# A change to a kernel

A Trainium2 kernel in raw Bass. Each change is traced through the code before it is run; then its result is given, and at the end why.

## The inputs

From the reference program:

~~~python
kernel_name = 'mk_gnn_preln_d4_gnn_r8_c2b613'
~~~

The reference program's inputs, by name, type and shape:

~~~text
x: float32 [1250, 512]
src: int32 [20000]
dst: int32 [20000]
edge_type_2: int32 [20000]
edge_weight: float32 [20000]
node_vec: float32 [1250]
L0_gnn_basis1: float32 [30, 512, 512]
L0_gnn_att1: float32 [2, 30]
L0_gnn_gate_w1: float32 [2, 512, 1]
L0_gnn_root1: float32 [512, 512]
L0_gnn_bias1: float32 [512]
L0_gnn_basis2: float32 [30, 512, 512]
L0_gnn_att2: float32 [2, 30]
L0_gnn_gate_w2: float32 [2, 512, 1]
L0_gnn_root2: float32 [512, 512]
L0_gnn_bias2: float32 [512]
L1_gnn_W0_1: float32 [512, 512]
L1_gnn_W1_1: float32 [512, 512]
L1_gnn_b1: float32 [512]
L1_gnn_W0_2: float32 [512, 512]
L1_gnn_W1_2: float32 [512, 512]
L1_gnn_b2: float32 [512]
L2_gnn_Ws_self: float32 [3, 512, 512]
L2_gnn_Ws_neigh: float32 [3, 512, 512]
L2_gnn_bs: float32 [3, 512]
L3_gnn_W: float32 [4, 512, 128]
L3_gnn_a: float32 [4, 256]
~~~

## The kernel

This version passes the check below. Parts that the changes do not touch are left out, as marked.

~~~python
from contextlib import ExitStack
import numpy as np
import concourse.bass as bass
from concourse import mybir
F32 = mybir.dt.float32
F32R = mybir.dt.float32r
BF16 = mybir.dt.bfloat16
I32 = mybir.dt.int32
U8 = mybir.dt.uint8
ALU = mybir.AluOpType
ACT = mybir.ActivationFunctionType
AX = mybir.AxisListType
NODES, H, EDGES, HEADS, LAT = 1250, 512, 20000, 4, 128
P = 125
NT = NODES // P
# ... lines 16 to 22 left out
PW = 2 * P
# ... lines 24 to 29 left out
BASES = 30
# ... lines 31 to 34 left out
SLOPE = 0.2
RGCN0, RGCN1, CONV0, CONV1, SAGE0, SAGE1, SAGE2, GAT = range(8)
# ... lines 37 to 45 left out
def z_before(l):
    return NT * sum(rels(m) for m in range(l))
def layer_of_z(q):
    return next(l for l in range(GAT + 1) if q < z_before(l + 1))
def splits_before(l):
    return NT * sum(rels(m) for m in range(l) if not is_conv(m))
def rest_tiles_before(l):
    return NT * sum(not is_conv(m) for m in range(l))
def rest_before(l):
    return NT * sum(rels(m) for m in range(l) if not is_conv(m))
def loads_before(l):
    return sum(7 if m == RGCN0 else 4 if m in (RGCN1, GAT) else 3 for m in range(l))
# ... lines 58 to 66 left out
def build(nc, a, out):
    ctx = ExitStack()
    with ctx:
        def sb(name, shape, dt=F32):
            return ctx.enter_context(nc.sbuf_tensor(name, shape, dt))
        def sem(name):
            return ctx.enter_context(nc.semaphore(name))
# ... lines 74 to 81 left out
        x_d = scratch("x_resid", [3, NODES, H], F32)
        hin_d = scratch("conv_in", [NODES, H], F32)
        rows_d = scratch("gat_rows", [8, NODES], F32)
        Z_AT, T_AT, SELF_AT, WTS_AT, WORK_AT, SUM_AT, RING_AT, HT_AT, BIAS_AT, END = (
            0, 20480, 26736, 31856, 38000, 41072, 45168, 50168, 51168, 52192)
        arena_at = -(-nc.sbuf_base // 32) * 32
        arena = sb("arena", [128, END])
# ... lines 89 to 92 left out
        wts_flat = arena[:, WTS_AT:WTS_AT + 3 * KT * H]
# ... lines 94 to 99 left out
        bias = arena[:, BIAS_AT:BIAS_AT + 2 * H].rearrange("p (n f) -> p n f", n=2)
# ... lines 101 to 104 left out
        rest_slab = nc.alloc_sbuf_tensor_at("rest_slab", [P, NODES], F32, offset=arena_at + 4 * (WTS_AT + KT * H))
# ... lines 106 to 149 left out
        raw_rows = arena[0:P, RING_AT + 2864:RING_AT + 2864 + 5 * PW].rearrange("p (v n c) -> p v n c", v=5, n=2)
        raw_count = arena[0:P, RING_AT + 4114:RING_AT + 4239].bitcast(BF16).rearrange("p (n c) -> p n c", n=2)
        raw_wbf = arena[0:P, RING_AT + 4240:RING_AT + 4320].bitcast(BF16)
        raw_wrest = arena[0:P, RING_AT + 4320:RING_AT + 4480]
        zfull = arena[:, 0:NT * H].rearrange("p (k f) -> p k f", k=NT)
        adjacency = arena[0:P, 5120:17620].rearrange("p (t n) -> p t n", t=NT)
        sums = arena[0:P, SUM_AT:SUM_AT + 6250].bitcast(BF16).rearrange("p (k n) -> p k n", k=NT)
        z_sage = rounded("z_sage", [128, 2, NT, H], 0)
        counts = rounded("counts", [128, NT, NODES], 10240)
        total = sums
        hh = arena[:, 0:NT * HEADS * (LAT + 1)].rearrange("p (t h f) -> p t h f", t=NT, h=HEADS)
# ... lines 161 to 172 stand in the diff
        prod = arena[:, T_AT + 3072:T_AT + 4096].rearrange("p (n f) -> p n f", n=2)
# ... lines 174 to 180 stand in the diff
        iota_c = sb("iota_c", [128, 128], BF16)
        table = sb("table", [128, 2, TILE_CHUNKS, 4])
        node_bf = sb("node_bf", [128, 2, NT // 2, 2, 4], BF16)
        coef_bf = sb("coef_bf", [128, 2, NT // 2, 5, 4], BF16)
        weight_rest = sb("weight_rest", [128, 2, NT // 2, 4])
        att = sb("att", [128, 2, 2 * BASES])
        gate_w = sb("gate_w", [128, 2, KT, 2])
        gates = sb("gates", [128, 2, 2])
        score_w = sb("score_w", [128, KT, 8])
        top = sb("top", [128, HEADS, NT])
        far = sb("far", [128, 1])
# ... lines 192 to 199 left out
        ps = ctx.enter_context(nc.psum_tensor("ps", [128, 8, 512], F32))
# ... lines 201 to 258 left out
        zact_mm = sem("zact_mm")
        zact_out = sem("zact_out")
# ... lines 261 to 266 left out
        x_stored = [sem(f"x_stored{n}") for n in range(2)]
# ... lines 268 to 280 left out
        score_row = sem("score_row")
        columns_ready = sem("columns_ready")
        score_copied = sem("score_copied")
        adrow_mm = sem("adrow_mm")
        adrow_ready = sem("adrow_ready")
        headrow_mm = sem("headrow_mm")
        headrow_ready = sem("headrow_ready")
        masked = sem("masked")
        top_ready = sem("top_ready")
        top_transposed = sem("top_transposed")
        top_row = sem("top_row")
# ... lines 292 to 300 stand in the diff
        head_out = sem("head_out")
        stored = sem("stored")
        def basis2_buffer(n):
            n = n % 4 if n < SUMS_EARLY else n % 2
            return basis2_near[:, n] if n < 2 else basis2_far[:, n]
        def hT_tile(g):
            l, t = divmod(g, NT)
            if l == RGCN1:
                return wts_flat[:, KT * P * t:KT * P * (t + 1)].rearrange("p (k c) -> p k c", k=KT) if t < 8 else hT[:, t - 8]
            if l == GAT:
                at = 22740 + KT * P * t if t < 7 else 47322 + KT * P * (t - 7)
                return arena[:, at:at + KT * P].rearrange("p (k c) -> p k c", k=KT)
            return hT[:, g % 2]
# ... lines 314 to 323 stand in the diff
            return eng.value_load(overflow[0:1, 0:1], min_val=0, max_val=1)
        def rows(ap2d, t):
            return ap2d[t * P:(t + 1) * P, :]
        def agg_before(l):
            return NT * l
        def wait_tiles(eng, n):
            if n <= NT * GAT:
                eng.wait_ge(zvec_mm, n)
            else:
                eng.wait_ge(zact_mm, z_before(GAT) + n - NT * GAT)
        def wait_z_empty(eng, q):
            l = layer_of_z(q)
            if is_conv(l) or l == GAT:
                eng.wait_ge(zact_out, q + 1)
            else:
                eng.wait_ge(split_done, splits_before(l) + q - z_before(l) + 1)
        MOST_ROWS = 120
        @block.sync
        def _(sp):
# ... lines 343 to 347 left out
            def load_basis2(n):
                b, kh = divmod(n, 2)
# ... lines 350 to 354 left out
            for n in range(NBAS):
                kh, m = divmod(n, BASES)
                j, q = divmod(m, 2)
# ... lines 358 to 383 left out
            def load_rests(l):
                wait_tiles(sp, NT * (l + 1))
                for n in range(NT * rels(l)):
                    t, r = divmod(n, rels(l))
# ... lines 388 to 403 left out
            sp.wait_ge(hin_stored, 16 * NT)
            for n in range(2):
                half = slice(5 * n, 5 * n + 5)
                move(adjacency[:, half].rearrange("p t n -> p (t n)"), weight_d[:, 25 * n:25 * n + 25, :].rearrange("p m c -> p (m c)"), adjacency_in)
            with sp.If(general != 0):
                sp.wait_ge(agg_mm, agg_before(SAGE0))
                for k in range(NT):
                    if k:
                        sp.wait_ge(degree_used, k)
                    sp.dma_start(rest_slab[:, :].rearrange("p (m c) -> p m c", c=PW), total_d[:, 5 * k:5 * k + 5, :]).then_inc(degree_in, 16)
                sp.wait_ge(degree_used, NT)
# ... lines 415 to 429 stand in the diff
                        sp.wait_ge(attn, i)
                    k = i % NT
                    sp.dma_start(total_row.rearrange("p (m c) -> p m c", c=PW), total_d[:, 5 * k:5 * k + 5, :]).then_inc(total_in, 16)
                    if i % NT == TOP_ROWS_AT + 3 and 1 <= i // NT < HEADS - 1:
                        load_head_rows(i // NT + 1)
                for h in range(HEADS):
                    store_head(h)
            with sp.Else():
                store_head(0)
                load_head_rows(2)
                store_head(1)
                load_head_rows(3)
                store_head(2)
                store_head(3)
            sp.wait_ge(stored, 32 * HEADS)
        @block.gpsimd
        def _(pool):
            pool.dma_start(att[:, 0, :], a["L0_gnn_att1"].rearrange("r b -> (r b)").partition_broadcast(128)).then_inc(att_in, 16)
            pool.dma_start(att[:, 1, :], a["L0_gnn_att2"].rearrange("r b -> (r b)").partition_broadcast(128)).then_inc(att_in, 16)
            pool.memset(ident[:, :], 0.0).then_inc(pool_step, 1)
            pool.memset(tri, 1.0).then_inc(pool_step, 1)
            pool.memset(ones_f, 1.0).then_inc(const_ready, 1)
            pool.memset(eps[:, :], LN_EPS).then_inc(const_ready, 1)
            pool.memset(far[:, :], FAR).then_inc(const_ready, 1)
            pool.iota(iota_c[:, :], [[1, 128]], base=0, channel_multiplier=0,
                      allow_small_or_imprecise_dtypes=True).then_inc(const_ready, 1)
# ... lines 456 to 459 left out
            pool.affine_select(out=ident[:, :], in_=ident[:, :], compare_op=ALU.not_equal, fill=1.0,
                               base=0, pattern=[[-1, 128]], channel_multiplier=1).then_inc(pool_step, 1)
            pool.wait_ge(pool_step, 4)
            pool.tensor_tensor(ident_pair, ident[:, 0:64], ident[:, 64:128], ALU.add).then_inc(const_ready, 1)
# ... lines 464 to 466 left out
            def load_layer(l):
                if l == RGCN0:
# ... lines 469 to 474 left out
                    pool.dma_start(bias[:, 0], a["L0_gnn_bias1"].partition_broadcast(128)).then_inc(weights_in, 16)
                elif l == RGCN1:
                    pool.dma_start(wts[:, 2], a["L0_gnn_root2"].rearrange("(p k) f -> p k f", p=128)).then_inc(weights_in, 16)
                    pool.dma_start(bias[:, 1], a["L0_gnn_bias2"].partition_broadcast(128)).then_inc(weights_in, 16)
# ... lines 479 to 481 left out
                elif is_conv(l):
# ... lines 483 to 485 left out
                    pool.dma_start(bias[:, l % 2], a["L1_gnn_b" + s].partition_broadcast(128)).then_inc(weights_in, 16)
                elif is_sage(l):
                    pool.dma_start(wts[:, 0], a["L2_gnn_Ws_neigh"][l - SAGE0].rearrange("(k p) f -> p k f", p=128)).then_inc(weights_in, 16)
                    pool.dma_start(wts[:, 2], a["L2_gnn_Ws_self"][l - SAGE0].rearrange("(k p) f -> p k f", p=128)).then_inc(weights_in, 16)
                    pool.dma_start(bias[:, l % 2], a["L2_gnn_bs"][l - SAGE0].partition_broadcast(128)).then_inc(weights_in, 16)
                else:
                    for hd in range(HEADS):
                        pool.dma_start(wts[:, 0, :, hd * LAT:(hd + 1) * LAT],
                                       a["L3_gnn_W"][hd].rearrange("(k p) f -> p k f", p=128)).then_inc(weights_in, 16)
            def load_x(q, src):
                if q == 0:
                    pool.wait_ge(basis2_used, NBAS)
                if q >= 2:
                    pool.wait_ge(x_ready, q - 1)
                    pool.wait_ge(x_stored[q % 2], 16 * ((q - 2) // 2 + 1))
                pool.dma_start(xin[0:P, q % 2], src).then_inc(x_in[q % 2], 16)
            load_layer(RGCN0)
            with nc.allow_non_contiguous_dma(reason="one scale per node"):
# ... lines 504 to 520 left out
            for l in LAYERS:
                wait_tiles(pool, NT * (l + 1))
                load_layer(l + 1)
                if l == CONV0:
                    pool.wait_ge(typed_summed, NT)
                    for hd in range(HEADS):
                        pool.dma_start(gat_w[:, :, hd * LAT:(hd + 1) * LAT],
                                       a["L3_gnn_W"][hd].rearrange("(k p) f -> p k f", p=128)).then_inc(a_in, 16)
                    for v in range(2):
                        pool.dma_start(a_both[:, v].rearrange("p (h f) -> p h f", h=HEADS),
                                       a["L3_gnn_a"][:, (1 - v) * LAT:(2 - v) * LAT].partition_broadcast(128)).then_inc(a_in, 16)
                if l in (RGCN1, CONV1, SAGE2):
                    blk = (RGCN1, CONV1, SAGE2).index(l)
                    if blk:
                        for n in range(2):
                            pool.wait_ge(x_stored[n], 16 * 5 * blk)
# ... lines 537 to 542 left out
                    for t in range(NT):
                        q = NT * blk + t
                        pool.wait_ge(x_ready, q + 1)
                        pool.dma_start(rows(x_d[blk], t), xin[0:P, q % 2]).then_inc(x_stored[q % 2], 16)
# ... lines 547 to 556 left out
            pool.wait_ge(x_stored[0], 16 * 15)
            pool.wait_ge(x_stored[1], 16 * 15)
            pool.wait_ge(transposed, NT * (GAT + 1))
            pool.dma_start(selfs[0:P], x_d[2].rearrange("(t p) f -> p t f", p=P)).then_inc(x3_in, 16)
            pool.wait_ge(agg_mm, agg_before(GAT))
            pool.memset(hh[:, :, :, LAT:LAT + 1], 1.0).then_inc(gat_in, 1)
        @block.tensor
        def _(pe):
# ... lines 565 to 568 left out
            def turn_fields():
                pe.wait_ge(fields_ready, 1)
                for n in range(2):
                    for v in range(4):
                        last = pe.transpose(ps[0:P, 4 + n, v * RP:(v + 1) * RP], fields[:, v, n * HALF:(n + 1) * HALF], ident[0:RP, 0:RP])
# ... lines 574 to 580 left out
            def turn_places():
                pe.wait_ge(places_ready, 1)
                pe.wait_ge(rec_ready, 1)
                for n in range(2):
                    last = pe.transpose(ps[0:P, 4 + n, 4 * RP:5 * RP], fields[:, 4, n * HALF:(n + 1) * HALF], ident[0:RP, 0:RP])
# ... lines 586 to 603 left out
            for n in range(NBAS):
                kh, m = divmod(n, BASES)
                j, q = divmod(m, 2)
# ... lines 607 to 629 left out
            def transpose_tile(l, t):
# ... lines 631 to 636 left out
                for k in range(KT):
                    last = pe.transpose(ps[:, g % 2, k * P:(k + 1) * P], h_all[0:P, t, k * 128:(k + 1) * 128], ident[0:P, 0:P])
# ... lines 639 to 653 left out
            def z_product(l, t, r=0, ks=range(KT)):
                q = z_before(l) + rels(l) * t + r
                w = w2 if l == RGCN1 else wts
                last = product(z_bank(q), l, t, lambda k: w[:, r, k, :], ks)
                if ks[-1] == KT - 1:
                    last.then_inc(zact_mm, 1)
# ... lines 660 to 683 left out
            def aggregate_tile(l, t):
# ... lines 685 to 694 left out
                elif is_rgcn(l):
# ... lines 696 to 771 left out
            def node_scores(t):
                g = NT * GAT + t
# ... lines 774 to 780 left out
            for l in LAYERS[2:]:
# ... lines 782 to 789 left out
                if is_conv(l):
                    pe.wait_ge(zact_out, z_before(l + 1))
# ... lines 792 to 796 left out
                for t in range(NT):
                    aggregate_tile(l, t)
                    if l == SAGE2 and t:
                        transpose_tile(GAT, t - 1)
                    if l == SAGE2 and t > 1:
                        node_scores(t - 2)
            transpose_tile(GAT, NT - 1)
            node_scores(NT - 2)
            node_scores(NT - 1)
            pe.wait_ge(score_row, 2)
            for t in range(NT):
                last = pe.transpose(ps[0:P, 3, 8 * t:8 * t + 8], score_rows[:, t * P:(t + 1) * P], ident[0:8, 0:8])
            last.then_inc(columns_ready, 1)
            def spread_scores(h):
                if h >= 2:
                    pe.wait_ge(adrow_ready, h - 1)
                for c in range(3):
                    nodes = slice(512 * c, min(512 * c + 512, NODES))
# ... lines 815 to 830 stand in the diff
            spread_scores(1)
            pe.wait_ge(score_copied, 1)
            pe.wait_ge(weights_in, 16 * loads_before(GAT + 1))
            for t in range(NT):
                z_product(GAT, t)
                if t == 1:
# ... lines 837 to 862 stand in the diff
                                         start=(k == 0 and t % 3 == 0), stop=(k == NT - 1), skip_group_check=True)
                    last.then_inc(attn_used, 1)
        @block.scalar
        def _(act):
            x_rows = a["x"].rearrange("(t p) f -> p t f", p=P)
            act.dma_start(first_x[0:MOST_ROWS], x_rows[0:MOST_ROWS]).then_inc(first_x_in, 16)
            act.dma_start(first_x[MOST_ROWS:P], x_rows[MOST_ROWS:P]).then_inc(first_x_in, 16)
            act.wait_ge(const_ready, 7)
            act.wait_ge(att_in, 32)
            for b in range(2):
                half = slice(64 * b, 64 * b + 64)
                last = act.activation(att_pair[half], att[half, 0, :].rearrange("p (r j b) -> p j r b", r=2, b=2)[:, :, :, b], ACT.Copy)
                last.then_inc(pairs_ready, 1)
            act.wait_ge(pairs_ready, 2)
            def gather_fields():
                act.wait_ge(fields_turned, 1)
                act.wait_ge(table_clear, 16)
                for n in range(2):
                    last = act.activation(rec.rearrange("p (c n) f -> p n f c", n=2)[:, n], ps[0:P, 4 + n, 0:4 * RP].rearrange("p (f c) -> p f c", f=4), ACT.Copy)
                last.then_inc(rec_ready, 1)
            def std(q):
                act.wait_ge(var_ready, q + 1)
                act.activation(mv[0:P, 2:3], mv[0:P, 1:2], ACT.Sqrt, bias=eps[0:P, :]).then_inc(std_ready, 1)
# ... lines 886 to 889 left out
            def empty_pair(m):
                qd, qp = divmod(m, NT // 2)
# ... lines 892 to 895 left out
                act.activation(typed[0:P, qd, :, PW * qp:PW * (qp + 1)].rearrange("p r (b c) -> p b r c", b=2),
                               both[:, :, PW:2 * PW].rearrange("p b (r c) -> p b r c", r=2), ACT.Copy)
                act.activation(stage_c[:, m % 3], both[:, :, 0:P], ACT.Copy)
                act.activation(stage_w[:, m % 3], both[:, :, P:PW], ACT.Copy).then_inc(pair_act, 1)
                if m:
                    store_pair(m - 1)
            for d in range(BASES):
# ... lines 903 to 906 left out
                if d == 18:
                    act.wait_ge(basis_used, BASES)
                    for q in range(2):
                        for r in range(2):
                            last = act.activation(wts[0:64, r, 2 * q:2 * q + 2], ps[64 * r:64 * r + 64, 2 * q:2 * q + 2, :], ACT.Copy)
                        last.then_inc(combined_act, 1)
                if d == 14:
                    act.wait_ge(first_var, 1)
                    act.activation(first_mv[:, :, 2], first_mv[:, :, 1], ACT.Sqrt, bias=eps[0:P, :]).then_inc(first_std, 1)
                if d >= 25 and d % 2 == 1:
                    empty_pair((d - 25) // 2)
                for r in range(2):
                    last = act.activation(diag[:, d % 4, 64 * r:64 * r + 64], ident_pair, ACT.Copy,
                                          scale=att_pair[:, d % (BASES // 2), r:r + 1])
# ... lines 921 to 923 left out
            for q in range(2):
                act.activation(wts[64:128, 0, 2 * q:2 * q + 2], ps[0:64, 4 - 4 * q:6 - 4 * q, :], ACT.Copy).then_inc(combined_act, 1)
            def copy_hT(l, t):
                g = NT * l + t
                act.wait_ge(transposed, g + 1)
                if g >= 2 and l not in (RGCN1, GAT):
                    wait_tiles(act, g - 1)
                act.activation(hT_tile(g).rearrange("p k c -> p (k c)"), ps[:, g % 2, 0:KT * P], ACT.Copy).then_inc(hT_ready, 1)
# ... lines 932 to 938 left out
            def high_part(l, t, r=0):
                q = z_before(l) + rels(l) * t + r
                act.wait_ge(zact_mm, q + 1)
                bank = ps[0:P, z_at(l, q), :]
                if is_rgcn(l):
                    act.activation(z_rel[0:P, t, r, 0, :], bank, ACT.Copy, scale=gates[0:P, (NT * l + t) % 2, r:r + 1]).then_inc(zact_out, 1)
                elif is_sage(l):
                    act.activation(z_sage[0:P, 0, t, :], bank, ACT.Copy).then_inc(zact_out, 1)
                elif is_conv(l):
                    act.activation(zfull[0:P, t, :], bank, ACT.Copy).then_inc(zact_out, 1)
                else:
                    act.activation(hh[0:P, t, :, 0:LAT], bank.rearrange("p (h f) -> p h f", h=HEADS), ACT.Copy).then_inc(zact_out, 1)
            def widen(g):
# ... lines 952 to 954 left out
                act.activation(wide[0:P, g % 2], typed[0:P, :, :, t * P:(t + 1) * P], ACT.Copy).then_inc(widened, 1)
# ... lines 956 to 1005 left out
            def copy_scores(n):
                act.wait_ge(score_mm, (8, NT)[n])
                if n == 0:
                    act.activation(score_rows[:, 0:8 * P].rearrange("p (n c) -> p n c", n=2), ps[0:8, 2:4, 0:4 * P], ACT.Copy).then_inc(score_row, 1)
                else:
                    act.activation(score_rows[:, 8 * P:NODES], ps[0:8, 4, 0:2 * P], ACT.Copy).then_inc(score_row, 1)
            for t in range(NT):
                std(2 * NT + t)
                if t:
                    copy_hT(GAT, t - 1)
                act.wait_ge(agg_mm, agg_before(SAGE2) + t + 1)
                act.activation(counts[0:P, t, :], counts[0:P, t, :].bitcast(F32), ACT.Relu, bias=far[0:P, :], scale=-FAR).then_inc(masked, 1)
            copy_scores(0)
            copy_hT(GAT, NT - 1)
            copy_scores(1)
# ... lines 1021 to 1032 stand in the diff
                high_part(GAT, t)
                if t == 1:
# ... lines 1035 to 1070 stand in the diff
            def step(ins):
                steps[0] += 1
                ins.then_inc(dve_step, 1)
                dve.wait_ge(dve_step, steps[0])
            dve.wait_ge(const_ready, 7)
            dve.wait_ge(edge_in, 64)
            step(dve.tensor_copy(sd, raw[:, 0:2].rearrange("p v c -> p (v c)").bitcast(I32)))
            step(dve.tensor_scalar(quo, sd, float(P), None, ALU.is_ge))
            for k in range(2, NT):
                step(dve.scalar_tensor_tensor(quo, sd, float(k * P), quo, ALU.is_ge, ALU.add))
            qs, qd = quo[:, 0:RC], quo[:, RC:2 * RC]
            dve.tensor_scalar(first_diag, ident[0:RP, 0:RP], qd[:, 0:1], None, ALU.mult).then_inc(firsts_ready, 1)
            dve.scalar_tensor_tensor(fields[:, 0:2].rearrange("p v c -> p (v c)"), quo, -float(P), sd, ALU.mult, ALU.add)
            dve.tensor_scalar(fields[:, 2, :], raw[:, 2, :].bitcast(I32), 0, None, ALU.not_equal)
            dve.tensor_copy(fields[:, 3, :], raw[:, 3, :]).then_inc(fields_ready, 1)
            dve.scalar_tensor_tensor(bucket, qd, float(NT), qs, ALU.mult, ALU.add)
            dve.memset(same_dst[:, :, 0:1], 0.0)
            dve.tensor_tensor(same_dst[:, :, 1:RC], qd[:, 1:RC].unsqueeze(1).broadcast_to([RP, NT, RC - 1]),
                              qd[:, 0:RC - 1].unsqueeze(1).broadcast_to([RP, NT, RC - 1]), ALU.is_equal)
            step(dve.tensor_tensor(tile_hot, qs.unsqueeze(1).broadcast_to([RP, NT, RC]),
                                   iota_c[0:RP, 0:NT].unsqueeze(2).broadcast_to([RP, NT, RC]), ALU.is_equal))
            hot_row, same_row, running_row = (v.rearrange("p k c -> p (k c)") for v in (tile_hot, same_dst, running))
            step(dve.tensor_tensor_scan(running_row, same_row, hot_row, 0.0, ALU.mult, ALU.add))
# ... lines 1094 to 1096 left out
            dve.scalar_tensor_tensor(later_tile, ps[0:RP, 6, 0:RP], qd[:, RC - 1:RC], tri[0:RP, 0:RP], ALU.is_lt, ALU.mult)
            dve.scalar_tensor_tensor(same_tile, ps[0:RP, 6, 0:RP], qd[:, RC - 1:RC], tri[0:RP, 0:RP], ALU.is_equal, ALU.mult).then_inc(tails_ready, 1)
            step(dve.scalar_tensor_tensor(lag, qd[:, 0:1], -8.0, part[0:RP, :], ALU.mult, ALU.add))
# ... lines 1100 to 1104 left out
            step(dve.tensor_tensor(tile_hot[:, :, 0], ps[0:RP, 6, 128:128 + NT], starts, ALU.add))
            step(dve.tensor_tensor_scan(running_row, same_row, hot_row, 0.0, ALU.mult, ALU.add))
            step(dve.tensor_copy(tile_hot[:, :, 0], starts))
            step(dve.tensor_tensor(running, running, tile_hot, ALU.mult))
            step(dve.tensor_reduce(rank, running.rearrange("p k c -> p c k"), AX.X, ALU.add))
            step(dve.tensor_scalar(drops, rank, MOST + 0.5, None, ALU.is_ge))
            dve.tensor_reduce(faults[:, 2:3], drops, AX.X, ALU.max).then_inc(faults_ready, 1)
            step(dve.tensor_scalar(high, rank, 128.5, -float(128 * CHUNKS - 1), ALU.is_ge, ALU.mult))
            step(dve.scalar_tensor_tensor(high, bucket, 2.0, high, ALU.mult, ALU.add))
            step(dve.tensor_scalar(rank, rank, -1.0, float(CHUNKS), ALU.add, ALU.mult))
            step(dve.tensor_tensor(rank, rank, high, ALU.add))
            dve.wait_ge(faults_summed, 1)
            step(dve.tensor_reduce(skipped, ps[:, 6, 256:260], AX.X, ALU.add))
            dve.tensor_scalar(overflow[:, :], skipped, 0.5, None, ALU.is_ge).then_inc(overflow_ready, 1)
            step(dve.tensor_scalar(skipped, skipped, float(SLOTS), None, ALU.mult))
            dve.tensor_scalar(fields[:, 4, :], rank, skipped[0:RP], None, ALU.add).then_inc(places_ready, 1)
            def norm_relu(q, xt, ht):
# ... lines 1122 to 1125 left out
                step(dve.tensor_scalar(ht, xt, mv[0:P, 0:1], mv[0:P, 3:4], ALU.subtract, ALU.mult))
                dve.tensor_scalar(ht, ht, 0.0, None, ALU.max).then_inc(h_ready, 1)
            def sum_basis2(n):
                b, kh = divmod(n, 2)
# ... lines 1130 to 1133 left out
                for r in range(2):
                    w = w2[:, r, 2 * kh:2 * kh + 2, :]
                    coef = att[:, 1, r * BASES + b:r * BASES + b + 1]
                    if b == 0:
                        last = dve.tensor_scalar(w, half, coef, None, ALU.mult)
                    else:
                        last = dve.scalar_tensor_tensor(w, half, coef, w, ALU.mult, ALU.add)
# ... lines 1141 to 1152 left out
            for t in range(NT):
                last = dve.tensor_scalar(first_x[0:P, t], first_x[0:P, t], first_mv[:, t, 0:1], first_mv[:, t, 3:4], ALU.subtract, ALU.mult)
# ... lines 1155 to 1164 left out
            dve.tensor_copy(iota2, iota_c[:, :].unsqueeze(2).broadcast_to([128, 128, 2]))
            def split_edges(u):
# ... lines 1167 to 1172 left out
                dve.tensor_scalar(coef[:, :, 3, :], edges[:, :, :, 2], -1.0, 1.0, ALU.mult, ALU.add)
                step(dve.tensor_copy(coef[:, :, 0, :], edges[:, :, :, 3]))
                step(dve.tensor_tensor(weight_rest[:, n], edges[:, :, :, 3], coef[:, :, 0, :], ALU.subtract))
                dve.engine_nop().then_inc(table_used, 1)
                step(dve.tensor_copy(coef[:, :, 1, :], weight_rest[:, n]))
                step(dve.tensor_tensor(coef[:, :, 2, :], weight_rest[:, n], coef[:, :, 1, :], ALU.subtract))
            def heat(m):
                u, i = divmod(m, NT // 2)
# ... lines 1181 to 1183 left out
                def spread(values, n):
                    return values.unsqueeze(2).broadcast_to([128, n, 128, 2])
                def each(v0, v1):
                    return hot[:, v0:v1].rearrange("p v b c j -> p (v b) c j")
                def again(v, n):
                    return hot[:, v].rearrange("p b c j -> p (b c j)").unsqueeze(1).broadcast_to([128, n, 512])
                if m >= 2:
                    dve.wait_ge(hot_used, m - 1)
                dve.tensor_tensor(each(0, 2), iota2.unsqueeze(1).broadcast_to([128, 4, 128, 2]), spread(nodes, 4), ALU.is_equal).then_inc(nodes_hot, 1)
                dve.wait_ge(nodes_hot, m + 1)
                dve.tensor_tensor(each(2, 5), again(1, 3), spread(coefs[:, 0:6], 6), ALU.mult)
                dve.tensor_tensor(each(5, 7), again(0, 2), spread(coefs[:, 6:10], 4), ALU.mult).then_inc(hot_ready, 1)
            def low_part(l, t, r=0):
                q = z_before(l) + rels(l) * t + r
                dve.wait_ge(zact_out, q + 1)
                bank = ps[0:P, 2 + q % 2, :]
                if is_rgcn(l):
                    ins = dve.scalar_tensor_tensor(z_rel[0:P, t, r, 1, :], bank, gates[0:P, (NT * l + t) % 2, r:r + 1],
                                                   z_rel[0:P, t, r, 0, :], ALU.mult, ALU.subtract)
# ... lines 1203 to 1205 left out
            def self_term(l, t):
# ... lines 1207 to 1209 left out
                if is_conv(l):
                    dve.scalar_tensor_tensor(selfs[0:P, t], bank, node_scale[0:P, t:t + 1], bias[0:P, l % 2, :],
                                             ALU.mult, ALU.add).then_inc(zvec_out, 1)
                else:
                    dve.tensor_tensor(selfs[0:P, t], bank, bias[0:P, l % 2, :], ALU.add).then_inc(zvec_out, 1)
# ... lines 1215 to 1245 left out
            def all_edges():
# ... lines 1247 to 1256 left out
                first(dve.tensor_scalar(tile_base, iota_c[0:P, 0:NT], float(P), None, ALU.mult))
# ... lines 1258 to 1264 left out
                dve.engine_nop().then_inc(chunk_hot, 1)
                dve.engine_nop().then_inc(chunk_used, 1)
                dve.engine_nop().then_inc(raw_pair, 1)
                with dve.Fori(0, NT) as qd:
                    with dve.Fori(0, NT // 2) as qp:
# ... lines 1270 to 1275 left out
                        for bb in range(2):
# ... lines 1277 to 1279 left out
                            with dve.Fori(0, EC) as c:
# ... lines 1281 to 1285 left out
                                for s in range(3):
                                    dve.tensor_scalar(onehots[0:P, 0, 2 + s, :], iota_c[0:P, :], dst, raw_w[:, s, bass.ds(c, 1)], ALU.is_equal, ALU.mult)
                                dve.tensor_scalar(onehots[0:P, 0, 5, :], iota_c[0:P, :], dst, raw_type[:, 1, bass.ds(c, 1)], ALU.is_equal, ALU.mult)
                                dve.tensor_scalar(onehots[0:P, 1, 0, :], iota_c[0:P, :], dst, raw_type[:, 0, bass.ds(c, 1)], ALU.is_equal, ALU.mult).then_inc(chunk_hot, 1)
# ... lines 1290 to 1292 left out
                        for v in range(3):
                            if v < 2:
                                near = typed[0:P, bass.ds(qd, 1), v, :].rearrange("p o n -> p (o n)")[:, bass.ds(qp * PW, PW)].rearrange("p (n c) -> p n c", n=2)
                                mark(dve.tensor_scalar(near, blk(v), float(MOST), None, ALU.min))
                            else:
                                near = raw_count
                                mark(dve.tensor_copy(near, blk(v)))
                            wait_marks()
                            mark(dve.tensor_tensor(raw_rows[:, (3, 4, 2)[v]], blk(v), near, ALU.subtract))
                        mark(dve.tensor_copy(raw_rows[:, 1], blk(0)))
                        wait_marks()
                        dve.tensor_tensor(raw_rows[:, 1], raw_rows[:, 1], blk(1), ALU.add)
# ... lines 1305 to 1309 left out
            def epilogue(l, t):
# ... lines 1311 to 1314 left out
                if is_sage(l):
                    ins = dve.scalar_tensor_tensor(tmp, bank, inv_deg[0:P, t:t + 1], selfs[0:P, t], ALU.mult, ALU.add)
                else:
                    ins = dve.tensor_tensor(tmp, bank, selfs[0:P, t], ALU.add)
# ... lines 1319 to 1330 left out
                if l == CONV1:
                    dve.wait_ge(hin_in[t % 2], 16 * (t // 2 + 1))
                    step(dve.scalar_tensor_tensor(tmp, tmp, 0.0, hin[0:P, t % 2], ALU.max, ALU.add))
                    step(dve.scalar_tensor_tensor(x, tmp, 0.5, x, ALU.mult, ALU.add))
                else:
                    step(dve.tensor_tensor(x, x, tmp, ALU.add))
                norm_relu(q, x, h_all[0:P, t])
                dve.engine_nop().then_inc(x_ready, 1)
            def add_rests(l):
                if is_conv(l):
                    return
                with dve.If(general != 0):
                    for t in range(NT):
                        dve.wait_ge(rest_used, rest_before(l) + (t + 1) * rels(l))
                        if is_sage(l):
                            dve.scalar_tensor_tensor(selfs[0:P, t], ps[0:P, 6, :], inv_deg[0:P, t:t + 1], selfs[0:P, t], ALU.mult, ALU.add).then_inc(rest_out, 1)
                        else:
                            dve.tensor_tensor(selfs[0:P, t], ps[0:P, 6, :], selfs[0:P, t], ALU.add).then_inc(rest_out, 1)
# ... lines 1349 to 1357 left out
            dve.engine_nop().then_inc(w2_ready, 1)
# ... lines 1359 to 1365 left out
            def score_weights(n):
                v, kp = divmod(n, 2)
                if n == 0:
                    dve.wait_ge(a_in, 96)
                step(dve.tensor_tensor(prod, gat_w[:, 2 * kp:2 * kp + 2, :], a_both[:, v:v + 1, :].broadcast_to([128, 2, H]), ALU.mult))
                step(dve.tensor_reduce(score_w[:, 2 * kp:2 * kp + 2, 4 * v:4 * v + 4], prod.rearrange("p k (h f) -> p k h f", h=HEADS), AX.X, ALU.add))
                dve.engine_nop().then_inc(score_w_ready, 1)
            dve.wait_ge(node_in, 16)
            dve.wait_ge(hin_stored, 16 * NT)
            for l in LAYERS[2:]:
                dve.wait_ge(weights_in, 16 * loads_before(l + 1))
                for t in range(NT):
# ... lines 1378 to 1382 left out
                    if l == CONV0:
                        dve.tensor_tensor_reduce(sums[:, t, :], typed[0:P, t, 0, :], typed[0:P, t, 1, :],
                                                 1.0, 0.0, ALU.add, ALU.add, inv_deg[0:P, t:t + 1]).then_inc(typed_summed, 1)
                if l == SAGE0:
                    with dve.If(general != 0):
                        for k in range(NT):
                            dve.wait_ge(degree_in, 16 * (k + 1))
                            dve.tensor_reduce(inv_deg[0:P, k:k + 1], rest_slab[:, :], AX.X, ALU.add).then_inc(degree_used, 1)
                        dve.wait_ge(degree_used, NT)
                    step(dve.tensor_scalar(inv_deg[0:P, :], inv_deg[0:P, :], 1.0, None, ALU.max))
                    step(dve.reciprocal(inv_deg[0:P, :], inv_deg[0:P, :]))
                add_rests(l)
                for t in range(NT):
                    epilogue(l, t)
# ... lines 1397 to 1403 stand in the diff
                                              1.0, NEG, ALU.subtract, ALU.max, top[0:P, h, t:t + 1]))
            def finish_tops(h):
                src = score[0:P, :, 4 + h]
                step(dve.tensor_tensor(top[0:P, h], top[0:P, h], src, ALU.add))
                step(dve.scalar_tensor_tensor(top[0:P, h], top[0:P, h], SLOPE, top[0:P, h], ALU.mult, ALU.max))
                dve.tensor_tensor(score2[0:P, h, 0], top[0:P, h], src, ALU.subtract)
                dve.scalar_tensor_tensor(score2[0:P, h, 1], src, -SLOPE, top[0:P, h], ALU.mult, ALU.add).then_inc(top_ready, 1)
            dve.wait_ge(masked, NT)
            for h in range(HEADS - 1):
                dve.wait_ge(adrow_ready, h + 1)
                for t in range(NT):
# ... lines 1415 to 1455 stand in the diff
                        finish_tops(HEADS - 1)
                finish_head(HEADS - 1)
            steps_before = steps[0]
            with dve.If(general == 0):
                attention(lambda i: total[:, i % NT, :], lambda i: None)
            with dve.Else():
                steps[0] = steps_before
                attention(lambda i: total_row, lambda i: dve.wait_ge(total_in, 16 * (i + 1)))
_INS = ["x", "src", "dst", "edge_type_2", "edge_weight", "node_vec",
        "L0_gnn_basis1", "L0_gnn_att1", "L0_gnn_gate_w1", "L0_gnn_root1", "L0_gnn_bias1",
        "L0_gnn_basis2", "L0_gnn_att2", "L0_gnn_gate_w2", "L0_gnn_root2", "L0_gnn_bias2",
        "L1_gnn_W0_1", "L1_gnn_W1_1", "L1_gnn_b1", "L1_gnn_W0_2", "L1_gnn_W1_2", "L1_gnn_b2",
        "L2_gnn_Ws_self", "L2_gnn_Ws_neigh", "L2_gnn_bs", "L3_gnn_W", "L3_gnn_a"]
def kernel(**inputs):
# ... lines 1470 to 1477 left out
    out = nc.dram_tensor("out_x", (NODES, H), F32, kind="ExternalOutput").ap()
# ... lines 1479 to 1481 left out
~~~

## The check

Each version is built for the chip and then run in the instruction-level simulator with its race detector on. The run must end, and the outputs must be finite and agree with the reference within bounds. A version can fail by a data race, a semaphore race, a deadlock, NaN or inf, wrong values, a read of memory that it has not written, or a refusal by the build. The simulator fills memory that was never written with NaN and refuses most reads of bytes that still belong to an earlier tile.

## Change 1, to the kernel above

~~~diff
--- before.py
+++ after.py
@@ -161,12 +161,11 @@
         ad_rows = nc.alloc_sbuf_tensor_at("ad_rows", [128, HEADS, NODES], F32, offset=arena_at + 4 * 5160)
         max_t = nc.alloc_sbuf_tensor_at("max_t", [P, NT, P], F32, offset=arena_at + 4 * HT_AT)
         attn_t = arena[:, 5160:7660].rearrange("p (n c) -> p n c", n=2)
-        neg_t = [arena[:, WTS_AT:WTS_AT + NODES], arena[:, 7660:7660 + NODES]]
+        scaled = arena[0:P, WTS_AT:WTS_AT + NT * LAT].rearrange("p (t f) -> p t f", t=NT)
         pos_t = arena[:, 22740:22740 + 3 * NODES].rearrange("p (n c) -> p n c", n=3)
         head_rows = [[arena[:, at:at + NODES] for at in pair] for pair in ((33904, 35154), (36404, WORK_AT))]
         score_rows = arena[0:8, 48822:48822 + NODES]
         top_rows = arena[0:2 * NT, 51418:51418 + 2 * P].rearrange("p (n c) -> p n c", n=2)
-        neg_vec = arena[0:P, 47322:47322 + NODES]
         total_row = arena[0:P, SUM_AT:SUM_AT + NODES]
         gat_w = arena[:, T_AT:T_AT + KT * H].rearrange("p (k f) -> p k f", k=KT)
         a_both = arena[:, T_AT + 2048:T_AT + 3072].rearrange("p (v f) -> p v f", v=2)
@@ -174,7 +173,7 @@
         small = work_flat[:, 2048:3072]
         rden = small[:, 64:64 + NT]
         minus_slope_dst = small[:, 128:128 + 4 * NT].rearrange("p (t v) -> p t v", v=4)
-        minus_dst = small[:, 192:192 + 4 * NT].rearrange("p (t v) -> p t v", v=4)
+        minus_rest_dst = small[:, 192:192 + 4 * NT].rearrange("p (t v) -> p t v", v=4)
         score = small[:, 256:256 + 8 * NT].rearrange("p (t v) -> p t v", v=8)
         score2 = small[:, 512:512 + 8 * NT].rearrange("p (h v t) -> p h v t", h=HEADS, v=2)
         ident = sb("ident", [128, 128])
@@ -292,9 +291,10 @@
         rows_stored = sem("rows_stored")
         headrow_in = sem("headrow_in")
         x3_in = sem("x3_in")
-        pos_ready = sem("pos_ready")
-        neg_ready = sem("neg_ready")
         below = sem("below")
+        above_zero = sem("above_zero")
+        shares_ready = sem("shares_ready")
+        head_scaled = sem("head_scaled")
         expd = sem("expd")
         attn = sem("attn")
         attn_used = sem("attn_used")
@@ -314,10 +314,8 @@
         def z_at(l, q):
             return (3 if l == GAT else 2) + q % 2
         TOP_ROWS_AT = 3
-        def vector_neg(i):
-            return i >= (HEADS - 2) * NT and i % 2 == 1
         def top_bank(h):
-            return 3 if h in (1, 2) else 7
+            return 3 if h == 2 else 7
         block = ctx.enter_context(nc.Block())
         def overflowed(eng):
             eng.wait_ge(overflow_ready, 1)
@@ -415,15 +413,20 @@
                 for l in (SAGE0, SAGE1, SAGE2):
                     load_rests(l)
             def load_head_rows(h):
-                sp.wait_ge(top_row, h - 1)
+                if h == 1:
+                    for n in range(2):
+                        sp.wait_ge(x_stored[n], 16 * 15)
+                sp.wait_ge(top_row, h)
                 sp.dma_start(rows_d.rearrange("(v h) (t c) -> h v t c", v=2, t=NT)[h], top_rows[:, h % 2, :]).then_inc(rows_stored, 16)
-                sp.wait_ge(rows_stored, 16 * (h - 1))
-                sp.wait_ge(expd, NT * (h - 1))
+                sp.wait_ge(rows_stored, 16 * h)
+                if h >= 2:
+                    sp.wait_ge(below, NT * (h - 1))
                 for v in range(2):
                     sp.dma_start(head_rows[h % 2][v], rows_d[4 * v + h].partition_broadcast(128)).then_inc(headrow_in, 16)
             def store_head(h):
                 sp.wait_ge(head_out, h + 1)
                 move(out.rearrange("(t p) f -> p t f", p=P)[:, :, h * LAT:(h + 1) * LAT], selfs[:, :, h * LAT:(h + 1) * LAT], stored)
+            load_head_rows(1)
             with sp.If(general != 0):
                 for i in range(HEADS * NT):
                     if i >= 1:
@@ -815,16 +818,18 @@
                     last = pe.matmul(ps[:, 5 * (1 - h % 2) + c, 0:nodes.stop - nodes.start], lhsT=ident[0:8, h:h + 1].broadcast_to([8, 128]),
                                      rhs=score_rows[:, nodes], start=True, stop=True)
                 last.then_inc(adrow_mm, 1)
-            def spread_tops(h):
-                pe.wait_ge(top_ready, h + 1)
+            def spread_tops():
+                pe.wait_ge(top_ready, 1)
                 for v in range(2):
                     pe.wait_ge(adrow_ready, 3 + v)
-                    if h:
-                        pe.wait_ge(headrow_ready, v + 1)
                     for t in range(NT):
-                        last = pe.matmul(ps[:, 5 * (1 - v) + t // 4, (t % 4) * P:(t % 4 + 1) * P], lhsT=score2[0:P, h, v, t:t + 1].broadcast_to([P, 128]),
+                        last = pe.matmul(ps[:, 5 * (1 - v) + t // 4, (t % 4) * P:(t % 4 + 1) * P], lhsT=score2[0:P, 0, v, t:t + 1].broadcast_to([P, 128]),
                                          rhs=ident[0:P, 0:P], start=True, stop=True)
                     last.then_inc(headrow_mm, 1)
+            def transpose_tops(h):
+                pe.wait_ge(top_ready, h + 1)
+                pe.transpose(ps[0:2 * NT, top_bank(h), 256:256 + P], score2[0:P, h].rearrange("p v t -> p (v t)"),
+                             ident[0:P, 0:P]).then_inc(top_transposed, 1)
             pe.wait_ge(agg_out, agg_before(GAT))
             pe.wait_ge(hT_ready, NT * (GAT + 1))
             spread_scores(0)
@@ -837,26 +842,23 @@
                     spread_scores(2)
                 if t == 3:
                     spread_scores(3)
-                if t == 6:
-                    spread_tops(0)
-            spread_tops(1)
-            def transpose_tops(h):
-                pe.wait_ge(top_ready, h + 1)
-                pe.transpose(ps[0:2 * NT, top_bank(h), 256:256 + P], score2[0:P, h].rearrange("p v t -> p (v t)"),
-                             ident[0:P, 0:P]).then_inc(top_transposed, 1)
+                if t == 5:
+                    spread_tops()
+            pe.wait_ge(headrow_ready, 1)
+            transpose_tops(1)
             pe.wait_ge(zact_out, z_before(GAT + 1))
-            pe.wait_ge(headrow_ready, 4)
+            pe.wait_ge(headrow_ready, 2)
             pe.wait_ge(gat_in, 1)
             for h in range(HEADS):
-                if h >= 2:
-                    pe.wait_ge(top_row, h - 1)
+                if h:
+                    pe.wait_ge(top_row, h)
                 for k in range(NT):
                     if k == TOP_ROWS_AT and 1 <= h < HEADS - 1:
-                        pe.wait_ge(head_out, h)
+                        pe.wait_ge(head_scaled, h)
                         transpose_tops(h + 1)
                     pe.wait_ge(attn, h * NT + k + 1)
                     if k == 0 and h >= 2:
-                        pe.wait_ge(head_out, h - 1)
+                        pe.wait_ge(head_scaled, h - 1)
                     for t in range(NT):
                         last = pe.matmul(ps[0:P, 4 * (h % 2) + t // 3, (t % 3) * (LAT + 1):(t % 3 + 1) * (LAT + 1)],
                                          lhsT=attn_t[0:P, (h * NT + k) % 2, t * P:(t + 1) * P], rhs=hh[0:P, k, h, :],
@@ -1021,12 +1023,12 @@
             def copy_ad_row(h):
                 act.wait_ge(adrow_mm, h + 1)
                 act.activation(ad_rows[:, h, :], ps[:, 5 * (1 - h % 2):5 * (1 - h % 2) + 3, :].rearrange("p n c -> p (n c)")[:, 0:NODES], ACT.Copy).then_inc(adrow_ready, 1)
-            def copy_head_rows(h):
+            def copy_head_rows():
                 for v in range(2):
-                    act.wait_ge(headrow_mm, 2 * h + v + 1)
+                    act.wait_ge(headrow_mm, v + 1)
                     b0 = 5 * (1 - v)
-                    act.activation(head_rows[h][v][:, 0:8 * P].rearrange("p (n c) -> p n c", n=2), ps[:, b0:b0 + 2, 0:4 * P], ACT.Copy)
-                    act.activation(head_rows[h][v][:, 8 * P:NODES], ps[:, b0 + 2, 0:2 * P], ACT.Copy).then_inc(headrow_ready, 1)
+                    act.activation(head_rows[0][v][:, 0:8 * P].rearrange("p (n c) -> p n c", n=2), ps[:, b0:b0 + 2, 0:4 * P], ACT.Copy)
+                    act.activation(head_rows[0][v][:, 8 * P:NODES], ps[:, b0 + 2, 0:2 * P], ACT.Copy).then_inc(headrow_ready, 1)
             copy_ad_row(0)
             copy_ad_row(1)
             for t in range(NT):
@@ -1035,36 +1037,34 @@
                     copy_ad_row(2)
                 if t == 3:
                     copy_ad_row(3)
-                if t == 6:
-                    copy_head_rows(0)
-            for n in range(2):
-                act.wait_ge(x_stored[n], 16 * 15)
-            copy_head_rows(1)
+                if t == 5:
+                    copy_head_rows()
             def copy_top_rows(h):
-                act.wait_ge(top_transposed, h - 1)
+                act.wait_ge(top_transposed, h)
+                if h == 3:
+                    act.wait_ge(rows_stored, 16)
                 act.activation(top_rows[:, h % 2, :], ps[0:2 * NT, top_bank(h), 256:256 + P], ACT.Copy).then_inc(top_row, 1)
-            def below_pos(i):
+            def scale_head(h, t):
+                if t == 0:
+                    act.wait_ge(shares_ready, h + 1)
+                    if h:
+                        act.wait_ge(head_out, h)
+                c0 = (t % 3) * (LAT + 1)
+                last = act.activation(scaled[:, t, :], ps[0:P, 4 * (h % 2) + t // 3, c0:c0 + LAT], ACT.Copy, scale=rden[0:P, t:t + 1])
+                if t == NT - 1:
+                    last.then_inc(head_scaled, 1)
+            copy_top_rows(1)
+            for i in range(HEADS * NT):
                 h, k = divmod(i, NT)
-                if k == 0 and h < 2:
-                    act.wait_ge(headrow_ready, 2 * h + 2)
-                elif k == 0:
-                    act.wait_ge(headrow_in, 32 * (h - 1))
-                if i == 1:
-                    act.wait_ge(top_ready, 3)
-                if i >= 3:
-                    act.wait_ge(attn, i - 2)
-                if not vector_neg(i):
-                    act.activation(neg_t[i % 2][0:P], head_rows[h % 2][1][0:P], ACT.Relu, bias=minus_slope_dst[0:P, k, h:h + 1])
-                act.activation(pos_t[0:P, i % 3], head_rows[h % 2][0][0:P], ACT.Relu, bias=minus_dst[0:P, k, h:h + 1]).then_inc(pos_ready, 1)
-            below_pos(0)
-            below_pos(1)
-            for i in range(HEADS * NT):
                 act.wait_ge(below, i + 1)
+                act.activation(pos_t[0:P, i % 3], pos_t[0:P, i % 3], ACT.Relu, bias=minus_slope_dst[0:P, k, h:h + 1]).then_inc(above_zero, 1)
+                act.wait_ge(above_zero, i + 1)
                 act.activation(pos_t[0:P, i % 3], pos_t[0:P, i % 3], ACT.Exp, scale=-1.0).then_inc(expd, 1)
-                if i + 2 < HEADS * NT:
-                    below_pos(i + 2)
-                if i % NT == TOP_ROWS_AT and 1 <= i // NT < HEADS - 1:
-                    copy_top_rows(i // NT + 1)
+                if k == TOP_ROWS_AT + 3 and 1 <= h < HEADS - 1:
+                    copy_top_rows(h + 1)
+                if h and 1 < k <= 6:
+                    scale_head(h - 1, 2 * (k - 2))
+                    scale_head(h - 1, 2 * (k - 2) + 1)
         @block.vector
         def _(dve):
             steps = [0]
@@ -1397,7 +1397,7 @@
             dve.wait_ge(columns_ready, 1)
             step(dve.tensor_copy(score[0:P].rearrange("p t v -> p (t v)"), ps[0:P, 3, 0:8 * NT]))
             dve.engine_nop().then_inc(score_copied, 1)
-            dve.tensor_scalar(minus_dst[0:P], score[0:P, :, 0:4], -1.0, None, ALU.mult)
+            dve.tensor_scalar(minus_rest_dst[0:P], score[0:P, :, 0:4], SLOPE - 1.0, None, ALU.mult)
             dve.tensor_scalar(minus_slope_dst[0:P], score[0:P, :, 0:4], -SLOPE, None, ALU.mult)
             def tile_top(h, t):
                 step(dve.tensor_tensor_reduce(max_t[:, :, :], ad_rows[0:P, h, :].rearrange("p (k c) -> p k c", k=NT), counts[0:P, :, t * P:(t + 1) * P].bitcast(F32),
@@ -1415,41 +1415,54 @@
                     tile_top(h, t)
                 finish_tops(h)
             dve.wait_ge(adrow_ready, HEADS)
-            def finish_head(h):
+            def head_shares(h):
                 dve.wait_ge(attn_used, NT * (h + 1))
+                if h:
+                    dve.wait_ge(head_scaled, h)
                 b0 = 4 * (h % 2)
                 den = ps[0:P, b0:b0 + 3, 0:3 * (LAT + 1)].rearrange("p n (c f) -> p n c f", c=3)[:, :, :, LAT]
                 step(dve.tensor_scalar(rden[0:P, 0:9].rearrange("p (n c) -> p n c", n=3), den, 1e-30, None, ALU.max))
                 step(dve.tensor_scalar(rden[0:P, 9:10], ps[0:P, b0 + 3, LAT:LAT + 1], 1e-30, None, ALU.max))
                 step(dve.reciprocal(rden[0:P], rden[0:P]))
+                dve.engine_nop().then_inc(shares_ready, 1)
+            def add_head(h):
+                dve.wait_ge(head_scaled, h + 1)
+                x = selfs[0:P, :, h * LAT:(h + 1) * LAT]
+                dve.tensor_tensor(x, scaled, x, ALU.add).then_inc(head_out, 1)
+            def finish_head(h):
+                head_shares(h)
+                b0 = 4 * (h % 2)
                 for t in range(NT):
                     c0 = (t % 3) * (LAT + 1)
                     x = selfs[0:P, t, h * LAT:(h + 1) * LAT]
                     last = dve.scalar_tensor_tensor(x, ps[0:P, b0 + t // 3, c0:c0 + LAT], rden[0:P, t:t + 1], x, ALU.mult, ALU.add)
                 last.then_inc(head_out, 1)
             dve.wait_ge(x3_in, 16)
-            dve.wait_ge(zact_out, z_before(GAT + 1))
+            dve.wait_ge(headrow_ready, 2)
             def smaller(i):
                 h, k = divmod(i, NT)
-                if vector_neg(i):
-                    dve.tensor_scalar(neg_vec, head_rows[h % 2][1][0:P], minus_slope_dst[0:P, k, h:h + 1], 0.0,
-                                      ALU.add, ALU.max).then_inc(neg_ready, 1)
-                    dve.wait_ge(neg_ready, sum(vector_neg(j) for j in range(i + 1)))
-                dve.wait_ge(pos_ready, i + 1)
-                neg = neg_vec if vector_neg(i) else neg_t[i % 2][0:P]
-                dve.tensor_tensor(pos_t[0:P, i % 3], pos_t[0:P, i % 3], neg, ALU.min).then_inc(below, 1)
+                if k == 0 and h:
+                    dve.wait_ge(headrow_in, 32 * h)
+                near, far_rows = (v[0:P] for v in head_rows[h % 2])
+                dve.scalar_tensor_tensor(pos_t[0:P, i % 3], near, minus_rest_dst[0:P, k, h:h + 1], far_rows, ALU.add, ALU.min).then_inc(below, 1)
             def attention(count, ready):
                 smaller(0)
+                smaller(1)
                 for i in range(HEADS * NT):
-                    if i + 1 < HEADS * NT:
-                        smaller(i + 1)
+                    h, k = divmod(i, NT)
+                    if i + 2 < HEADS * NT:
+                        if i:
+                            dve.wait_ge(attn, i)
+                        smaller(i + 2)
                     dve.wait_ge(expd, i + 1)
                     if i >= 2:
                         dve.wait_ge(attn_used, i - 1)
                     ready(i)
                     dve.tensor_tensor(attn_t[0:P, i % 2], pos_t[0:P, i % 3], count(i), ALU.mult).then_inc(attn, 1)
-                    if i % NT == 1 and i > NT:
-                        finish_head(i // NT - 1)
+                    if h and k == 1:
+                        head_shares(h - 1)
+                    if h and k == 8:
+                        add_head(h - 1)
                     if i < 2 * NT and i % 2 == 0:
                         tile_top(HEADS - 1, i // 2)
                     if i == 2 * NT - 1:
~~~

### Trace

1. The diff in order.
- Aliases: `neg_t` and `neg_vec` go. `scaled` comes at `WTS_AT` = 31856, 1280 floats to 33136.
- `minus_dst` becomes `minus_rest_dst`, same bytes.
- Semaphores: `pos_ready` and `neg_ready` go. `above_zero`, `shares_ready` and `head_scaled` come.
- `vector_neg` goes. `top_bank` gives 7, 3, 7 for heads 1, 2, 3.
- sync: `load_head_rows(1)` is new, and its counts shift by one head. The slot reuse wait is now on `below`.
- tensor: `spread_tops()` only for head 0, after t == 5. `transpose_tops(1)` is new. Waits on `head_out` become waits on `head_scaled`.
- scalar: Relu and Exp in place on `pos_t`, plus `copy_top_rows(1..3)` and `scale_head`.
- vector: `smaller` becomes one instruction, two ahead. `head_shares` and `add_head` replace `finish_head` for heads 0 to 2. The wait on `zact_out` becomes `headrow_ready` 2.

2. Does the arithmetic hold? Before, the value was min(relu(r0 - d), relu(r1 - 0.2d)). Now it is relu(min(r0 - 0.8d, r1) - 0.2d), since `minus_rest_dst` uses `SLOPE - 1.0` = -0.8. Relu is monotone, so the two agree up to rounding. The Exp with `scale=-1.0` is kept.

3. Operands. `smaller` takes two SBUF tensors and a [P,1] pointer scalar, all starting at partition 0. `scale_head` reads PSUM and writes fp32 SBUF with a pointer scale, which ScalarE accepts. `add_head` reads `scaled` and `selfs` as [125, 10, 128], equal shapes. Nothing illegal is seen.

4. PSUM bank 7 around `transpose_tops(1)`. `spread_tops` writes banks 5, 6, 7 for v=0 and 0, 1, 2 for v=1. The ScalarE read of banks 5 to 7 ends in the first `headrow_ready`, and `pe.wait_ge(headrow_ready, 1)` stands before `transpose_tops(1)`. Head 1 then uses banks 4 to 7 only after `pe.wait_ge(top_row, h)` with h=1, so the copy out of bank 7 has finished. Head 0 uses banks 0 to 3 after `headrow_ready` 2. These close.

5. The `pos_t` slots. `smaller(i+2)` writes slot (i+2)%3 = (i-1)%3, last read by the multiply of i-1, and `dve.wait_ge(attn, i)` covers that. For i=0, slot 2 is fresh within attention. Before attention, though, `pos_t` at 22740:26490 overlays `hT_tile` of GAT: tile 6 is at 22740 + 500*6 = 25740 to 26240, within slot 2 at 25240:26490. The removed wait `zact_out, z_before(GAT + 1)` covered all products. The new `headrow_ready` 2 follows PE through t=5 only. In program order product 6 comes directly after `spread_tops`, while `smaller(2)` comes after two other VectorE instructions. No printed semaphore orders product 6 before `smaller(2)`, if `product` reads `hT_tile`; its body is left out. This is a possible race. In time, product 6 is likely far ahead.

6. Row loads. sync waits for both `x_stored` at 240, `top_row` 1 and `rows_stored` 16, then writes `head_rows[1]` at 36404 and 38000. VectorE waits `headrow_in` 32 before `smaller(10)`. For h=2 the old head 0 rows must be consumed, and `below` 10 says so. `top_rows` slot 1 is rewritten by head 3 after `rows_stored` 16, which head 1's store alone supplies, since sync issues head 2's store later. Closed.

7. Now the new cross-engine ring, with numbers. ScalarE runs i in order. For h=1, `scale_head(0, 2*(k-2))` and the next tile run at k = 2..6: k=2 gives tiles 0 and 1, k=3 tiles 2 and 3, k=4 tiles 4 and 5, k=5 tiles 6 and 7, k=6 tiles 8 and 9. `last.then_inc(head_scaled, 1)` fires only for `t == NT - 1` = 9, so at i=16, in the second `if` of the loop body.

8. The first `if` of that same trip: `if k == TOP_ROWS_AT + 3 and 1 <= h < HEADS - 1`. `TOP_ROWS_AT = 3`, so k == 6, h == 1 holds, and `copy_top_rows(2)` is issued before `scale_head(0, 8)` and `scale_head(0, 9)`. It begins with `act.wait_ge(top_transposed, 2)`.

9. Who raises `top_transposed` to 2? `transpose_tops(1)` gives 1. The second comes from `transpose_tops(2)` in the PE loop at h=1, k=3, and directly before it stands `pe.wait_ge(head_scaled, h)` with h=1. No other line raises `head_scaled` than the one in `scale_head`.

10. Can ScalarE pass its wait some other way? ScalarE's queue is strict FIFO by the Trainium skill's page "TensorE: Matmul & The Clock Gate", and the wait is an instruction in that stream. PE needs `head_scaled` 1, which needs tile 9. Tile 9 sits behind the wait for `top_transposed` 2, which needs PE past the same line. The cycle has two members and no alternative supplier.

11. Is i=16 reached? VectorE at i=14 waits `attn` 14, issues `smaller(16)`, and has `below` 17. It then needs `attn_used` 13, and PE has finished k=0..2 of head 1, so 13 is there. `shares_ready` 1 was given at i=11 after `attn_used` 10. ScalarE therefore passes Relu and Exp of i=16 and stops in `copy_top_rows(2)`. VectorE at i=15 waits `attn_used` 14, which is PE's held k=3. sync waits for `top_row` 2 or `head_out` 1. All stop.

12. The later places, briefly. `add_head(0)` at i=18 waits `head_scaled` 1, and `scale_head(1, 0)` at i=22 waits `head_out` 1. Their order is sound but is never reached. Head 2 repeats the same inversion with `copy_top_rows(3)`.

13. Weighing. The ring of steps 8 to 10 holds on every schedule and in both branches of `general`. The overlap of step 5 would be met earlier if the detector judges by order rather than time, but it rests on an unseen operand and an unlikely delay of PE. The forecast is a hang in the attention loop at head 1, step 6.

Verdict before the run: it deadlocks (chance of passing: 3 in 100).

### Result

The version failed with a data race.

~~~text
RaceCondition: Single-core race (core 0)
WRITE(arena) without proper synchronization with prior op READ(arena) which is PE instruction #3680, but this WRITE is only synchronized with PE instructions through #3679.
Prior Instruction I-7280 :  PE Matmult wait:S[zact_out]>=95 out=[dt.float32@ps_set+1536:[[4096, 125], [1, 512]]] in=[dt.float32@arena_set+31856:[[52192, 128], [1, 512]], dt.float32@arena_set+25740:[[52192, 128], [1, 125]]] start_tensor_calc=True stop_tensor_calc=False tile_size=(128, 128) tile_position=(0, 0) 
Current Instruction I-11393 : DVE TensorScalarPtr out=[dt.float32@arena_set+25240:[[52192, 125], [1, 1250]]] in=[dt.float32@arena_set+33904:[[52192, 125], [1, 1250]], dt.float32@arena_set+40248:[[52192, 125], [1, 1]], dt.float32@arena_set+35154:[[52192, 125], [1, 1250]]] op0=AluOpType.add reverse0=False op1=AluOpType.min reverse1=False apply_transpose=False is_tensor_scalar_addr=False is_scalar_tensor_tensor=True is_tensor_tensor_scan=False negate_second_output=False  update:S[below]++1
~~~

## Trying a fix

Step 5 found it: I-7280 is product 6 reading 25740, I-11393 `smaller(2)` writing from 25240. A repair must supply `zact_mm` 97 there. Two rings behind it also go: steps 8 to 10, and sync's `store_head(0)` before `load_head_rows(2)`, while `smaller(20)` precedes `add_head(0)`.

~~~diff
--- before.py
+++ after.py
@@ -439,8 +439,8 @@
                     store_head(h)
             with sp.Else():
+                load_head_rows(2)
                 store_head(0)
-                load_head_rows(2)
+                load_head_rows(3)
                 store_head(1)
-                load_head_rows(3)
                 store_head(2)
                 store_head(3)
@@ -1061,9 +1061,9 @@
                 act.wait_ge(above_zero, i + 1)
                 act.activation(pos_t[0:P, i % 3], pos_t[0:P, i % 3], ACT.Exp, scale=-1.0).then_inc(expd, 1)
-                if k == TOP_ROWS_AT + 3 and 1 <= h < HEADS - 1:
-                    copy_top_rows(h + 1)
                 if h and 1 < k <= 6:
                     scale_head(h - 1, 2 * (k - 2))
                     scale_head(h - 1, 2 * (k - 2) + 1)
+                if k == TOP_ROWS_AT + 3 and 1 <= h < HEADS - 1:
+                    copy_top_rows(h + 1)
         @block.vector
         def _(dve):
@@ -1454,4 +1454,6 @@
                         if i:
                             dve.wait_ge(attn, i)
+                        else:
+                            wait_tiles(dve, NT * GAT + 7)
                         smaller(i + 2)
                     dve.wait_ge(expd, i + 1)
~~~

Product 6 raises `zact_mm` to 97, and PE needs nothing from attention to get there. At i=16 tile 9 now gives `head_scaled` before ScalarE waits for `top_transposed` 2. Sync loads head 2 before it waits for `head_out` 1, so `smaller(20)` at i=18 gets `headrow_in` 64; head 3 follows likewise. No space is added. A second overlap in the unprinted lines, or a bound missed by the new rounding, remains possible, but the printed counts close. Chance of passing: 84 in 100.

The patched version passed the check.

The run confirms that no race or deadlock is left in the path simulated; the patched version was not run on a chip. The wait cures the race: only `smaller(2)` gives up its start before product 6, and the change stays. The try's "must supply `zact_mm` 97" is too strict: the removed wait for `zact_out`, put back, would order the pair as well. Neither reordering was run alone, and no printed result names the branch of `general` taken, so the run alone does not prove the `sp.Else()` hunk; it rests on the printed counts. Scaling tile 9 earlier could also release `transpose_tops(2)`.

## Why change 1 failed

The deciding rule is the message's: a write must be ordered after the earlier read of the same bytes. In the passing kernel ScalarE wrote `pos_t` first, in `below_pos`, after `high_part(GAT, 9)` had waited for `zact_mm`. The change moved that first write to VectorE and dropped VectorE's `zact_out` wait.

On a chip nothing orders the pair either, but PE goes straight on to product 6 while VectorE runs two `smaller` instructions first. Corruption is therefore possible in principle and improbable in time; not run.

The trace in hindsight. Step 13 went wrong. Step 5 had the exact pair, yet step 13 ranked it below the hang because of "an unlikely delay of PE". The check has a race detector that judges by ordering, and `smaller(2)` at i = 0 comes long before i = 16. The printed `hT_tile` branch for GAT already placed tile 6 in slot 2; that product 6 reads it rested on left-out lines, and the message confirms it. Step 5 also credited only the removed `zact_out` wait; ScalarE's own `zact_mm` waits before `below_pos(0)` protected the first write too.

The ring of steps 8 to 10 recounts correctly, but no run showed it, since the race stopped the check first. One detail of step 11 is false: in the `general != 0` branch sync would wait not for `top_row` 2 but for `attn` 16, at the head of its trip i = 16, because VectorE is held at i = 15 with `attn` at 15; the ring stands all the same.

Step 12's "Their order is sound" is false for the `sp.Else()` branch: at i = 18 `smaller(20)` waits for `headrow_in` 64 ahead of `add_head(0)`, while sync waits for `head_out` 1 ahead of `load_head_rows(2)`. The patched version reorders both rings.

To carry over. When the first write to an aliased buffer moves to another engine, or a wait on the old readers is dropped or replaced by an earlier milestone, count which reads of each slot's bytes the waits that remain do not cover. With a race detector in the check, rank an unordered pair by where it is first met, not by how likely the timing is.
